# Rework of the last group's tail: closing work spread over Vector, GpSimd and Scalar engines, with the Scalar and Tensor orders of the final passes rearranged

A Trainium2 kernel in raw Bass, reviewed for correctness before it was run.

## The reference

~~~python
import numpy as np
import jax
import jax.numpy as jnp
def _softmax(x, axis=-1):
    return jax.nn.softmax(x, axis=axis)
def _gelu(x):
    return jax.nn.gelu(x, approximate=True)
def _silu(x):
    return jax.nn.silu(x)
def _sigmoid(x):
    return jax.nn.sigmoid(x)
def _layernorm(x, axis=-1, eps=1e-05):
    m = jnp.mean(x, axis=axis, keepdims=True)
    v = jnp.var(x, axis=axis, keepdims=True)
    return (x - m) / jnp.sqrt(v + eps)
def _scatter_add(tgt, idx, src, axis=0):
    return tgt.at[idx].add(src)
def _segment_sum(src, seg, n):
    return jax.ops.segment_sum(src, seg, n)
kernel_name = 'mk_xattn_ffn_d1_seqx_r4_727180'
def setup_inputs(seed: int=0):
    np.random.seed(seed)
    _w = jnp.asarray
    def _rec_inputs():
        import jax
        import jax.numpy as jnp
        _rk = jax.random.key(seed)
        x = 7.22e-05 + 1 * jax.random.normal(jax.random.fold_in(_rk, 1), (64, 256, 256), jnp.float32)
        _lenS = 256 - jax.random.randint(jax.random.fold_in(_rk, 7), (64,), 0, max(1, 256 // 4) + 1, jnp.int32)
        _lenS2 = 120 - jax.random.randint(jax.random.fold_in(_rk, 8), (64,), 0, max(1, 120 // 4) + 1, jnp.int32)
        _ctx_1024P = jax.random.normal(jax.random.fold_in(_rk, 11), (64, 16, 256), jnp.float32)
        _ctx_1024c = jax.random.dirichlet(jax.random.fold_in(_rk, 511), 0.3 * jnp.ones((16,), jnp.float32), (64, 120))
        _ctx_1024t = jnp.einsum('bsk,bkd->bsd', _ctx_1024c, _ctx_1024P)
        _ctx_1024t = _ctx_1024t * jax.lax.rsqrt(jnp.mean(jnp.square(_ctx_1024t)) + 1e-12) * 0.953939
        ctx_1024 = 4.13588e-05 + 0.999923 * (_ctx_1024t + 0.3 * jax.random.normal(jax.random.fold_in(_rk, 611), (64, 120, 256), jnp.float32))
        _validS = jnp.arange(256)[None, :] < _lenS[:, None]
        _validS2 = jnp.arange(120)[None, :] < _lenS2[:, None]
        _causal = jnp.tril(jnp.ones((256, 256), dtype=bool))
        mask_Bx1xS2_bk0 = jnp.logical_not(jnp.broadcast_to(_validS2[:, None, :], (64, 1, 120)))
        return (x, ctx_1024, mask_Bx1xS2_bk0)
    x, ctx_1024, mask_Bx1xS2_bk0 = _rec_inputs()
    def _L0_xattn_setup():
        import jax, jax.numpy as jnp
        import numpy as np
        B, S, E, H = (4, 512, 256, 16)
        DH = E // H
        def _make_heads(v, n_heads):
            b, n, e = v.shape
            return jnp.moveaxis(v.reshape(b, n, n_heads, e // n_heads), -2, 0)
        key = jax.random.key(seed)
        k1, k2, k3, k4, k5 = jax.random.split(key, 5)
        return {'query': jax.random.normal(k1, (B, S, E), dtype=jnp.float32), 'key': jax.random.normal(k2, (B, S, E), dtype=jnp.float32), 'value': jax.random.normal(k3, (B, S, E), dtype=jnp.float32), 'mask': jax.random.randint(k4, (B, 1, S), 0, 2).astype(bool), 'W_out': jax.random.normal(k5, (E, E), dtype=jnp.float32) / np.sqrt(E), 'scale': jnp.asarray(1.0, dtype=jnp.float32), 'log_C': jnp.asarray(np.log(10.0), dtype=jnp.float32)}
    _L0_xattn_all = _L0_xattn_setup()
    _L0_xattn_in = {k: v for k, v in _L0_xattn_all.items() if k in ('W_out', 'scale', 'log_C')}
    del _L0_xattn_all
    def _L0_ffn_setup():
        import jax, jax.numpy as jnp
        import numpy as np
        B, S, DIM = (4, 1024, 256)
        BASE_COUPLING = 0.1
        NUM_CYCLES = 3
        def _gelu(x):
            return jax.nn.gelu(x, approximate=False)
        def _coupling_net(h, w1, b1, w2, b2, w3, b3, w4, b4):
            h = _gelu(h @ w1 + b1)
            h = _gelu(h @ w2 + b2)
            h = _gelu(h @ w3 + b3)
            return jax.nn.sigmoid(h @ w4 + b4)
        def _global_net(h, w1, b1, w2, b2, w3, b3):
            h = _gelu(h @ w1 + b1)
            h = _gelu(h @ w2 + b2)
            return jax.nn.sigmoid(h @ w3 + b3)
        def _twist(x):
            o_r, o_i, p_r, p_i = jnp.split(x, 4, axis=-1)
            return jnp.concatenate([p_r, -p_i, -o_r, o_i], axis=-1)
        key = jax.random.key(seed)
        ks = jax.random.split(key, 9)
        d = DIM
        def w(k, fan_in, fan_out):
            return jax.random.normal(k, (fan_in, fan_out), dtype=jnp.float32) / np.sqrt(fan_in).astype(np.float32)
        inp = {'x': jax.random.normal(ks[0], (B, S, d), dtype=jnp.float32)}
        cn_dims = [(d, d), (d, d // 2), (d // 2, d // 4), (d // 4, 1)]
        for i, (a, b) in enumerate(cn_dims):
            inp[f'cn_w{i + 1}'] = w(ks[1 + i], a, b)
            inp[f'cn_b{i + 1}'] = jnp.zeros((b,), dtype=jnp.float32)
        gc_dims = [(d, d // 2), (d // 2, d // 4), (d // 4, 1)]
        for i, (a, b) in enumerate(gc_dims):
            inp[f'gc_w{i + 1}'] = w(ks[5 + i], a, b)
            inp[f'gc_b{i + 1}'] = jnp.zeros((b,), dtype=jnp.float32)
        inp['adaptive_range'] = jnp.full((1,), 0.2, dtype=jnp.float32)
        return inp
    _L0_ffn_all = _L0_ffn_setup()
    _L0_ffn_in = {k: v for k, v in _L0_ffn_all.items() if k in ('cn_w1', 'cn_b1', 'cn_w2', 'cn_b2', 'cn_w3', 'cn_b3', 'cn_w4', 'cn_b4', 'gc_w1', 'gc_b1', 'gc_w2', 'gc_b2', 'gc_w3', 'gc_b3', 'adaptive_range')}
    del _L0_ffn_all
    return {'x': x, 'ctx_1024': ctx_1024, 'mask_Bx1xS2_bk0': mask_Bx1xS2_bk0, 'L0_xattn_W_out': _L0_xattn_in['W_out'], 'L0_xattn_scale': _L0_xattn_in['scale'], 'L0_xattn_log_C': _L0_xattn_in['log_C'], 'L0_ffn_cn_w1': _L0_ffn_in['cn_w1'], 'L0_ffn_cn_b1': _L0_ffn_in['cn_b1'], 'L0_ffn_cn_w2': _L0_ffn_in['cn_w2'], 'L0_ffn_cn_b2': _L0_ffn_in['cn_b2'], 'L0_ffn_cn_w3': _L0_ffn_in['cn_w3'], 'L0_ffn_cn_b3': _L0_ffn_in['cn_b3'], 'L0_ffn_cn_w4': _L0_ffn_in['cn_w4'], 'L0_ffn_cn_b4': _L0_ffn_in['cn_b4'], 'L0_ffn_gc_w1': _L0_ffn_in['gc_w1'], 'L0_ffn_gc_b1': _L0_ffn_in['gc_b1'], 'L0_ffn_gc_w2': _L0_ffn_in['gc_w2'], 'L0_ffn_gc_b2': _L0_ffn_in['gc_b2'], 'L0_ffn_gc_w3': _L0_ffn_in['gc_w3'], 'L0_ffn_gc_b3': _L0_ffn_in['gc_b3'], 'L0_ffn_adaptive_range': _L0_ffn_in['adaptive_range']}
def reference(x, ctx_1024, mask_Bx1xS2_bk0, L0_xattn_W_out, L0_xattn_scale, L0_xattn_log_C, L0_ffn_cn_w1, L0_ffn_cn_b1, L0_ffn_cn_w2, L0_ffn_cn_b2, L0_ffn_cn_w3, L0_ffn_cn_b3, L0_ffn_cn_w4, L0_ffn_cn_b4, L0_ffn_gc_w1, L0_ffn_gc_b1, L0_ffn_gc_w2, L0_ffn_gc_b2, L0_ffn_gc_w3, L0_ffn_gc_b3, L0_ffn_adaptive_range):
    import jax
    import jax.numpy as jnp
    def _L0_xattn_ref(query, key, value, mask, W_out, scale, log_C):
        import jax, jax.numpy as jnp
        import numpy as np
        B, S, E, H = (4, 512, 256, 16)
        DH = E // H
        def _make_heads(v, n_heads):
            b, n, e = v.shape
            return jnp.moveaxis(v.reshape(b, n, n_heads, e // n_heads), -2, 0)
        q = _make_heads(query, H)
        k = _make_heads(key, H)
        v = _make_heads(value, H)
        d_k = q.shape[-1]
        u = jnp.einsum('hbqd,hbkd->hbqk', q, k) * scale / np.sqrt(d_k)
        logits = jnp.tanh(u) * jnp.exp(log_C)
        logits = jnp.where(mask, -jnp.inf, logits)
        attn = jax.nn.softmax(logits, axis=-1)
        out_heads = jnp.einsum('hbqk,hbkd->hbqd', attn, v)
        out = jnp.moveaxis(out_heads, 0, -2).reshape(query.shape)
        return out @ W_out.T
    def _L0_ffn_ref(x, cn_w1, cn_b1, cn_w2, cn_b2, cn_w3, cn_b3, cn_w4, cn_b4, gc_w1, gc_b1, gc_w2, gc_b2, gc_w3, gc_b3, adaptive_range):
        import jax, jax.numpy as jnp
        import numpy as np
        B, S, DIM = (4, 1024, 256)
        BASE_COUPLING = 0.1
        NUM_CYCLES = 3
        def _gelu(x):
            return jax.nn.gelu(x, approximate=False)
        def _coupling_net(h, w1, b1, w2, b2, w3, b3, w4, b4):
            h = _gelu(h @ w1 + b1)
            h = _gelu(h @ w2 + b2)
            h = _gelu(h @ w3 + b3)
            return jax.nn.sigmoid(h @ w4 + b4)
        def _global_net(h, w1, b1, w2, b2, w3, b3):
            h = _gelu(h @ w1 + b1)
            h = _gelu(h @ w2 + b2)
            return jax.nn.sigmoid(h @ w3 + b3)
        def _twist(x):
            o_r, o_i, p_r, p_i = jnp.split(x, 4, axis=-1)
            return jnp.concatenate([p_r, -p_i, -o_r, o_i], axis=-1)
        global_context = x.mean(axis=1, keepdims=True)
        gf = _global_net(global_context, gc_w1, gc_b1, gc_w2, gc_b2, gc_w3, gc_b3)
        out = x
        for _ in range(NUM_CYCLES):
            tf = _coupling_net(out, cn_w1, cn_b1, cn_w2, cn_b2, cn_w3, cn_b3, cn_w4, cn_b4)
            combined = 0.7 * gf + 0.3 * tf
            coupling = BASE_COUPLING + adaptive_range * (combined - 0.5) * 2.0
            out = out + coupling * _twist(out)
        return out
    x = x + _L0_xattn_ref(_layernorm(x, axis=-1), ctx_1024, ctx_1024, mask_Bx1xS2_bk0, L0_xattn_W_out, L0_xattn_scale, L0_xattn_log_C)
    x = x + _L0_ffn_ref(_layernorm(x, axis=-1), L0_ffn_cn_w1, L0_ffn_cn_b1, L0_ffn_cn_w2, L0_ffn_cn_b2, L0_ffn_cn_w3, L0_ffn_cn_b3, L0_ffn_cn_w4, L0_ffn_cn_b4, L0_ffn_gc_w1, L0_ffn_gc_b1, L0_ffn_gc_w2, L0_ffn_gc_b2, L0_ffn_gc_w3, L0_ffn_gc_b3, L0_ffn_adaptive_range)
    return x
_drawn_inputs = setup_inputs
def setup_inputs(seed=0):
    import zlib
    import numpy as np
    out = dict(_drawn_inputs(seed))
    spreads = {'L0_ffn_cn_b1': (0.0, 2.0),
     'L0_ffn_cn_b2': (0.0, 2.0),
     'L0_ffn_cn_b3': (0.0, 2.0),
     'L0_ffn_gc_b1': (0.0, 0.8),
     'L0_ffn_gc_b2': (0.0, 2.0)}
    factors = {'L0_ffn_cn_w1': 8.0,
     'L0_ffn_cn_w2': 8.0,
     'L0_ffn_cn_w3': 6.771,
     'L0_ffn_cn_w4': 7.833,
     'L0_ffn_gc_w1': 6.431,
     'L0_ffn_gc_w2': 6.558,
     'L0_ffn_gc_w3': 4.946}
    for name, (base, spread) in spreads.items():
        noise = np.random.default_rng([zlib.crc32(name.encode()), seed]).standard_normal(out[name].shape)
        drawn = base * np.exp(spread * noise) if base else spread * noise
        out[name] = jnp.asarray(drawn.astype(out[name].dtype))
    for name, factor in factors.items():
        out[name] = (out[name] * factor).astype(out[name].dtype)
    return out
~~~

## The kernel before

This version passed the check below.

Parts that the change does not touch are left out, as marked.

~~~python
from contextlib import ExitStack
import concourse.bass as bass
from concourse import mybir
ALU = mybir.AluOpType
ACT = mybir.ActivationFunctionType
AX = mybir.AxisListType
F32 = mybir.dt.float32
F16 = mybir.dt.float16
U8 = mybir.dt.uint8
P = 128
EPS = 1e-5
MASKED = -1e30
EXP_ROOM = 64.0
F_SCALE = 256.0
W_SCALE = 256.0
TINY = 1e-30
CT_LEAST = 1e-18
def xattn_ffn_kernel(nc, x, ctx, mask, W_out, scale, log_C,
                     cn_w1, cn_b1, cn_w2, cn_b2, cn_w3, cn_b3, cn_w4, cn_b4,
                     gc_w1, gc_b1, gc_w2, gc_b2, gc_w3, gc_b3, adaptive_range, out):
    NB, S, E = x.shape
    KEYS = ctx.shape[1]
    H, DH = 16, 16
    TT = S // P
    EK = E // P
    HALF = H // 2
    GROUPS4 = 4
    ROWS = 2 * DH
    HG = 4
    NG = H // HG
    SLOT = 2 * DH
    M2, M3 = cn_w2.shape[1], cn_w3.shape[1]
    G1, G2 = gc_w1.shape[1], gc_w2.shape[1]
    GROUP = 8
    CB = 2
    CT = CB * S
    CHUNKS = GROUP // CB
    CYCLES = 3
    PASSES = CYCLES * CHUNKS
    UPDATES = (CYCLES - 1) * CHUNKS
    LAG = 3
    XR = 16
    NLOAD = 4
    QR = 4
    VR = 4
    BANK = 512
    NGROUPS = NB // GROUP
    with ExitStack() as stack:
        def sb(name, shape, dt=F32):
            return stack.enter_context(nc.sbuf_tensor(name, shape, dt))
        def sem(name):
            return stack.enter_context(nc.semaphore(name))
# ... lines 53 to 103 left out
        SQ = 32
        QB = S // SQ
# ... lines 106 to 130 left out
        ct_least = sb("ct_least", [P, 1])
        ct_safe = sb("ct_safe", [P, 1])
        ct_neg = sb("ct_neg", [P, 1])
        ct_inv = sb("ct_inv", [P, 1])
        GT = TT * GROUP
        tok_th = sb("tok_th", [P, GT])
        tok_c = sb("tok_c", [P, CYCLES, GT])
        c12 = sb("c12", [P, GT])
        co_a2 = sb("co_a2", [P, GT])
        co_b2 = sb("co_b2", [P, GT])
        c3b2 = sb("c3b2", [P, GT])
        c3a2 = sb("c3a2", [P, GT])
        co_a3 = sb("co_a3", [P, GT])
        co_b3 = sb("co_b3", [P, GT])
        a3_r = sb("a3_r", [P, GT])
        b3_r = sb("b3_r", [P, GT])
        x_fac = sb("x_fac", [P, GT])
        x_add = sb("x_add", [P, GT])
        twisted = sb("twisted", [P, 2, TT, E])
        ps = stack.enter_context(nc.psum_tensor("ps", [P, 8, BANK], F32))
        ps_flat = ps[:].rearrange("p b n -> p (b n)")
        SCORE_BANK = 0
        PV_BANK = 4
        SIDE_BANK = 5
        TR_BANK = 6
        X_BANK = 7
        U_BANKS, V_BANKS = (0, 1), (2, 3)
        L2_BANKS = (4, 5)
        L3_BANK = TR_BANK
        SMALL_AT = S
        TOKEN_AT = S + 32
        L4_BANK = X_BANK
        L4_PAIR = (0, 1)
        def banks(first, n=1):
            return ps_flat[:, first * BANK:(first + n) * BANK]
        s_w, s_wt = sem("s_w"), sem("s_wt")
        s_mask = sem("s_mask")
# ... lines 168 to 197 left out
        s_uv = sem("s_uv")
        s_side = sem("s_side")
        s_h1 = sem("s_h1")
        s_l2, s_h2 = sem("s_l2"), sem("s_h2")
        s_l3, s_h3 = sem("s_l3"), sem("s_h3")
        s_l4, s_th = sem("s_l4"), sem("s_th")
        s_ct = sem("s_ct")
        s_mvu, s_upd = sem("s_mvu"), sem("s_upd")
        s_mvv, s_vupd = sem("s_mvv"), sem("s_vupd")
        s_ztok = sem("s_ztok")
        s_ttok = sem("s_ttok")
        s_row = [sem(f"s_row{n}") for n in range(2)]
        s_coef = sem("s_coef")
        s_tw, s_fac = sem("s_tw"), sem("s_fac")
        s_glob, s_gact, s_gcs = sem("s_glob"), sem("s_gact"), sem("s_gcs")
        s_ratio = sem("s_ratio")
        s_res = sem("s_res")
        s_end_tw_dve, s_end_tw_pool = sem("s_end_tw_dve"), sem("s_end_tw_pool")
        s_end_x, s_end_coef = sem("s_end_x"), sem("s_end_coef")
        COEFS = 16
        HIGH_AT = (2, 4)
        PARTS_FIRST = 2
        LOW_LAST = {2: ((0, 0), (0, 1)), 4: ((1, 0),), 7: ((1, 1),)}
        SIDE_PRODUCTS = {3: (0, 0, 4), 4: (0, 4, 6), 5: (1, 0, 4), 6: (1, 4, 6), 7: (2, 0, 4)}
        SIDE_OUT = {4: 0, 6: 1}
        END_TW_DVE, END_TW_POOL = (0, 2), (1, 3, 4, 5, 6, 7)
        LAST = NGROUPS - 1
        PART = GROUP // 2
        END_TOKEN_BANKS = (2, 3)
        COEFS_BOTH, COEFS_END = 8, 8
        N_PARITY, N_MASK, N_BIAS, N_MAX, N_WO, N_ROW, N_SPREAD = 2, 3, 6, 9, 10, 11, 12
        N_TWIST, N_CTOK, N_HIGH, N_SPLIT = 17, 24, 26, 28
        block = stack.enter_context(nc.Block())
        def col(ap):
            return ap.rearrange("(p a) -> p a", a=1)
        weight_loads = [
            (wo_in, W_out.rearrange("(k p) f -> p k f", p=P)),
            (w1, cn_w1.rearrange("(k p) f -> p k f", p=P)),
            (w2[:], cn_w2.rearrange("(k p) f -> p k f", p=P)),
            (w3[:], cn_w3),
            (w4col[0:M3, :], cn_w4), (w4col[M3:P, :], cn_w4),
            (g1[:], gc_w1.rearrange("(k p) f -> p k f", p=P)),
            (g2[:], gc_w2),
            (g3col[0:G2, :], gc_w3),
            (b1[:, 0:1], col(cn_b1[0:P])), (b1[:, 1:2], col(cn_b1[P:E])),
            (b2[:], col(cn_b2)),
            (b3[0:M3, :], col(cn_b3)), (b3[M3:P, :], col(cn_b3)),
            (gb1[:], col(gc_b1)),
            (gb2[0:G2, :], col(gc_b2)),
        ]
        scalar_loads = [(scal[:, n:n + 1], one.partition_broadcast(P))
                        for n, one in enumerate((scale, log_C, cn_b4, gc_b3, adaptive_range))]
        weight_loads += scalar_loads[2:]
        n_weights = 16 * (len(weight_loads) - 2)
        def slots():
            for i in range(-2, NB + LAG):
                yield "attention", i
                done = i - LAG
                if done >= 0 and (done + 1) % GROUP == 0:
                    yield "ffn", done // GROUP
        def end_source(n, t):
            return xy[:, (NB - GROUP + n) % XR, t * E:(t + 1) * E]
        def end_twisted(n, t):
            return v_t[:].rearrange("p k (b e) -> p (k b) e", e=TT * E)[:, n, t * E:(t + 1) * E]
        def end_x(n, t):
# ... lines 263 to 351 left out
        def _(eng):
# ... lines 353 to 397 left out
            def coefficients(g):
                done = COEFS * g
                for parity_row in s_row:
                    eng.wait_ge(parity_row, 16 * CB * TT * (UPDATES // 2) * (g + 1))
                eng.wait_ge(s_gcs, g + 1)
                eng.wait_ge(s_tw, TT * GROUP * g)
                eng.wait_ge(s_fac, TT * GROUP * g)
                first = g * GROUP % XR
                def step(needs, out, *args, scalar=False):
                    nonlocal count
                    eng.wait_ge(s_coef, done + needs)
                    (eng.tensor_scalar if scalar else eng.tensor_tensor)(out, *args).then_inc(s_coef, 1)
                    count += 1
# ... lines 411 to 505 left out
            for n in END_TW_POOL:
                eng.wait_ge(s_end_coef, COEFS_END * (n // PART) + 6)
                eng.wait_ge(s_mvu, EK * (UPDATES * LAST + CHUNKS + n % CHUNKS + 1))
                for t in range(TT):
                    one = t * GROUP + n
                    eng.tensor_scalar(end_twisted(n, t), end_source(n, t),
                                      neg2[:, (NB - GROUP + n) % XR, t:t + 1], b3_r[:, one:one + 1],
                                      ALU.add, ALU.mult).then_inc(s_end_tw_pool, 1)
        @block.vector
        def _(eng):
# ... lines 516 to 647 left out
            def side_out(g, m):
                eng.wait_ge(s_vec0, N_SPLIT)
                eng.wait_ge(s_sl1, EK * g + m + 1)
                if g:
                    eng.wait_ge(s_vupd, EK * (CHUNKS * (g - 1) + 1))
                    eng.wait_ge(s_mvu, EK * (UPDATES * (g - 1) + CHUNKS + 1))
                eng.tensor_scalar(v_t[:, m, 0:CT], banks(SIDE_BANK), uv_scale[:, 0:1], None, ALU.mult).then_inc(s_side, 1)
            def straight_first_out(g, m):
# ... lines 656 to 662 left out
            def update_both(g, p):
# ... lines 664 to 678 left out
                for b in range(CB):
                    eng.scalar_tensor_tensor(move_u[:, :, b * S:(b + 1) * S], *shifted(turn, chunk, b, v_t)).then_inc(s_mvu, 1)
                eng.wait_ge(s_mvv, CB * (number + 1))
                for b in range(CB):
                    one = slice(chunk * CT + b * S, chunk * CT + (b + 1) * S)
                    eng.wait_ge(s_mvu, CB * turn + b + 1)
                    eng.scalar_tensor_tensor(f_t[:, :, one], move_u[:, :, b * S:(b + 1) * S], ct_safe[:, 0:1], f_t[:, :, one],
                                             ALU.mult, ALU.add).then_inc(s_upd, 1)
                eng.scalar_tensor_tensor(v_t[:, :, tok], move_v[:], ct_neg[:, 0:1], v_t[:, :, tok],
                                         ALU.mult, ALU.add).then_inc(s_vupd, EK)
            def update_u(g, p):
                chunk = slot_of(p)[1]
                turn, number = UPDATES * g + p, CHUNKS * g + chunk
                tok = slice(chunk * CT, (chunk + 1) * CT)
                eng.wait_ge(s_th, turn + 1)
                move = move_v if p % 2 else move_u
                eng.wait_ge(s_vupd, EK * CHUNKS * (g + 1))
                eng.wait_ge(s_h1, EK * (PASSES * g + p + 1))
                eng.wait_ge(s_upd, EK * (turn if p == CHUNKS else turn - 1))
                for b in range(CB):
                    eng.scalar_tensor_tensor(move[:, :, b * S:(b + 1) * S], *shifted(turn, chunk, b, v_t)).then_inc(s_mvu, 1)
                if by_block(p):
                    eng.wait_ge(s_mvu, CB * (turn + 1))
                    for m in range(EK):
                        eng.scalar_tensor_tensor(f_t[:, m, tok], move[:, m, :], ct_safe[:, 0:1], f_t[:, m, tok],
                                                 ALU.mult, ALU.add).then_inc(s_upd, 1)
                else:
                    for b in range(CB):
                        one = slice(chunk * CT + b * S, chunk * CT + (b + 1) * S)
                        eng.wait_ge(s_mvu, CB * turn + b + 1)
                        eng.scalar_tensor_tensor(f_t[:, :, one], move[:, :, b * S:(b + 1) * S], ct_safe[:, 0:1],
                                                 f_t[:, :, one], ALU.mult, ALU.add).then_inc(s_upd, 1)
            def combine(b):
                eng.wait_ge(s_fac, TT * (b + 1))
                eng.wait_ge(s_tw, TT * (b + 1))
                q = E // 4
                y = xy[:, b % XR, :].rearrange("p (t a q) -> p t a q", t=TT, q=q)
                other = twisted[:, b % 2].rearrange("p t (a q) -> p t a q", q=q)
                eng.tensor_tensor(y[:, :, 0:4:3, :], y[:, :, 0:4:3, :], other[:, :, 2:0:-1, :], ALU.add).then_inc(s_res, 1)
                eng.tensor_tensor(y[:, :, 1:3, :], y[:, :, 1:3, :], other[:, :, 3::-3, :], ALU.subtract).then_inc(s_res, 1)
            def end_combine(n):
                if n in END_TW_DVE:
                    eng.wait_ge(s_end_tw_dve, TT * (END_TW_DVE.index(n) + 1))
                else:
                    eng.wait_ge(s_end_tw_pool, TT * (END_TW_POOL.index(n) + 1))
                eng.wait_ge(s_end_x, TT * (n + 1))
                q = E // 4
                y = xy[:, (NB - GROUP + n) % XR, :].rearrange("p (t a q) -> p t a q", t=TT, q=q)
                x_part = f_t[:].rearrange("p k (b t a q) -> p (k b) t a q", t=TT, a=4, q=q)[:, n]
                other = v_t[:].rearrange("p k (b t a q) -> p (k b) t a q", t=TT, a=4, q=q)[:, n]
                eng.tensor_tensor(y[:, :, 0:4:3, :], x_part[:, :, 0:4:3, :], other[:, :, 2:0:-1, :], ALU.add) \
                   .then_inc(s_res, 1)
                eng.tensor_tensor(y[:, :, 1:3, :], x_part[:, :, 1:3, :], other[:, :, 3::-3, :], ALU.subtract) \
                   .then_inc(s_res, 1)
            late = []
            for kind, i in slots():
                if kind == "attention":
                    new, nxt, here, old = ahead_in_slot(i), i + 1, i - 1, i - 2
                    if i == -2:
                        stats(0)
                        attention_constants()
                        stats(1)
                    if 0 <= here < NB:
                        attn_out(here, 0)
                    if 0 <= nxt < NB:
                        queries_out(nxt)
                    if new is not None and 2 <= new < NB:
                        stats(new)
                    if not after_ffn(i):
                        for b in late[:1]:
                            combine(b)
                    if place(i) in HIGH_AT:
                        high_half((i - LAG) // GROUP, HIGH_AT.index(place(i)))
                    if 0 <= nxt < NB:
                        keys_out(nxt)
# ... lines 754 to 779 left out
                else:
# ... lines 781 to 792 left out
                    for p in range(CHUNKS):
                        update_both(i, p)
                    for p in range(CHUNKS, UPDATES):
                        update_u(i, p)
                    late = list(range(i * GROUP, (i + 1) * GROUP))
            def end_coefficients(half):
                done = COEFS_END * half
                some = slice(half * PART, (half + 1) * PART)
                first = LAST * GROUP % XR + half * PART
                def part(buf):
                    return buf.rearrange("p (t b) -> p t b", b=GROUP)[:, :, some]
                by_batch = c_batch[:, some].unsqueeze(1).to_broadcast([P, TT, PART])
                neg_mean = neg2[:, first:first + PART, :].rearrange("p b t -> p t b")
                c3 = part(tok_c[:, CYCLES - 1, :])
                eng.wait_ge(s_coef, COEFS * LAST + COEFS_BOTH)
                eng.wait_ge(s_ttok, LAST + half + 1)
                eng.tensor_scalar(c3, part(tok_th[:]), c_tok[:, 0:1], None, ALU.mult).then_inc(s_end_coef, 1)
                eng.wait_ge(s_end_coef, done + 1)
                eng.tensor_tensor(c3, c3, by_batch, ALU.add).then_inc(s_end_coef, 1)
                eng.wait_ge(s_end_coef, done + 2)
                eng.tensor_tensor(part(c3b2[:]), c3, part(co_b3[:]), ALU.mult).then_inc(s_end_coef, 1)
                eng.tensor_tensor(part(c3a2[:]), c3, part(co_a3[:]), ALU.mult).then_inc(s_end_coef, 1)
                eng.wait_ge(s_end_coef, done + 3)
                eng.tensor_tensor(part(a3_r[:]), part(co_a3[:]), part(c3b2[:]), ALU.subtract).then_inc(s_end_coef, 1)
                eng.wait_ge(s_end_coef, done + 4)
                eng.tensor_tensor(part(b3_r[:]), part(co_b3[:]), part(c3a2[:]), ALU.add).then_inc(s_end_coef, 1)
                eng.wait_ge(s_end_coef, done + 5)
                eng.tensor_scalar(part(x_fac[:]), part(a3_r[:]), 1.0, None, ALU.add).then_inc(s_end_coef, 1)
                eng.tensor_tensor(part(x_add[:]), part(a3_r[:]), neg_mean, ALU.mult).then_inc(s_end_coef, 1)
            eng.wait_ge(s_mvu, EK * UPDATES * NGROUPS)
            end_coefficients(0)
            eng.wait_ge(s_end_coef, 6)
            for n in END_TW_DVE:
                for t in range(TT):
                    one = t * GROUP + n
                    eng.tensor_scalar(end_twisted(n, t), end_source(n, t),
                                      neg2[:, (NB - GROUP + n) % XR, t:t + 1], b3_r[:, one:one + 1],
                                      ALU.add, ALU.mult).then_inc(s_end_tw_dve, 1)
            end_coefficients(1)
            for n in range(GROUP):
                end_combine(n)
        @block.scalar
        def _(eng):
            eng.wait_ge(s_scal, 32)
            eng.activation(clip[:], scal[:, 1:2], ACT.Exp).then_inc(s_act0, 1)
            def tanh(b, n):
                eng.wait_ge(s_score, 2 * b + n + 1)
                if b >= 2:
                    eng.wait_ge(s_pv, 2 * (b - 2) + n + 1)
                eng.activation(probs[:, b % 2, n * HALF:(n + 1) * HALF, :].rearrange("k h q -> k (h q)"),
                               banks(SCORE_BANK, 4)[0:KEYS, :], ACT.Tanh, scale=u_scale[0:KEYS, 0:1]).then_inc(s_tanh, 1)
            def exp(b, n):
                eng.wait_ge(s_tanh, 2 * b + n + 1)
                p = probs[:, b % 2, n * HALF:(n + 1) * HALF, :].rearrange("k h q -> k (h q)")
                eng.activation(p, p, ACT.Exp, scale=clip[0:KEYS, 0:1], bias=exp_bias[:, b:b + 1]).then_inc(s_exp, 1)
            def features(b):
                eng.wait_ge(s_ftr, b + 1)
                if b >= GROUP:
                    g, chunk = b // GROUP, b % GROUP // CB
                    eng.wait_ge(s_h1, EK * (PASSES * (g - 1) + (CYCLES - 1) * CHUNKS + chunk + 1))
                    eng.wait_ge(s_glob, 3 * g)
                at = b % GROUP
                for k in range(EK):
                    eng.activation(f_t[:, k, at * S:(at + 1) * S], banks(TR_BANK)[:, k * S:(k + 1) * S],
                                   ACT.Identity, scale=F_SCALE, accum_out=f_sum[:, k, at:at + 1]).then_inc(s_ft, 1)
            def gelu1(g, p, halves=range(EK)):
                (cyc, chunk), n = slot_of(p), PASSES * g + p
                if n >= 2:
                    eng.wait_ge(s_l2, n - 1)
                for m in halves:
                    if cyc == 0 and chunk == 0:
                        eng.wait_ge(s_w, n_weights)
                        eng.wait_ge(s_u0, EK * g + m + 1)
# ... lines 866 to 869 left out
                    else:
                        eng.wait_ge(s_upd, EK * (UPDATES * g + p - CHUNKS) + (m + 1 if by_block(p - CHUNKS) else EK))
                        source, by = f_t[:, m, chunk * CT:(chunk + 1) * CT], 1.0
                    eng.activation(h1[:, p % 2, m, :], source, ACT.Gelu, bias=b1[:, m:m + 1], scale=by) \
                       .then_inc(s_h1, 1)
            def twisted_out(g, chunk, m):
                tok = slice(chunk * CT, (chunk + 1) * CT)
                eng.wait_ge(s_vec0, N_SPLIT)
                if g:
                    eng.wait_ge(s_upd, EK * (UPDATES * (g - 1) + CHUNKS + chunk + 1))
                eng.wait_ge(s_vl1, EK * ((CHUNKS - 1) * g + chunk - 1) + m + 1)
                source = banks(SIDE_BANK) if (chunk, m) == (1, 0) else banks(V_BANKS[m])
                eng.activation(v_t[:, m, tok], source, ACT.Identity, scale=uv_scale[:, 0:1]).then_inc(s_uv, 1)
            def straight_out(g, chunk, m):
                tok = slice(chunk * CT, (chunk + 1) * CT)
                eng.wait_ge(s_flo, EK * (CHUNKS * g + chunk + 1))
                eng.wait_ge(s_ul1, EK * (CHUNKS * g + chunk) + m + 1)
                eng.activation(f_t[:, m, tok], banks(U_BANKS[m]), ACT.Identity, scale=uv_scale[:, 0:1]).then_inc(s_uv, 1)
            def gelu2(g, p):
                n = PASSES * g + p
                eng.wait_ge(s_l2, n + 1)
                if n >= 2:
                    eng.wait_ge(s_l3, n - 1)
                eng.activation(h2[:, p % 2, :], banks(L2_BANKS[p % 2]), ACT.Gelu, bias=b2[:, 0:1]).then_inc(s_h2, 1)
            def gelu3(g, p):
                n = PASSES * g + p
                eng.wait_ge(s_l3, n + 1)
                if p < 2:
                    if g:
                        eng.wait_ge(s_ztok, CHUNKS * g)
                elif p - 2 < UPDATES:
                    eng.wait_ge(s_l4, UPDATES * g + p - 1)
                else:
                    eng.wait_ge(s_ztok, CHUNKS * g + p - 1 - UPDATES)
                eng.activation(h3[:, p % 2, :], banks(L3_BANK)[:, 0:S], ACT.Gelu, bias=b3[:, 0:1]).then_inc(s_h3, 1)
            def tanh4(g, p):
                turn = UPDATES * g + p
                eng.wait_ge(s_l4, turn + 1)
                if turn >= 2:
                    eng.wait_ge(s_mvu, EK * (turn - 1))
                    eng.wait_ge(s_row[turn % 2], 16 * CB * TT * (turn // 2))
                    before, cyc_before = (turn - 2) // UPDATES, (turn - 2) % UPDATES // CHUNKS
                    if cyc_before == 0:
                        eng.wait_ge(s_mvv, EK * (CHUNKS * before + (turn - 2) % UPDATES + 1))
                source = ps[:, L4_PAIR[0]:L4_PAIR[1] + 1, 0:S] if paired(p) else ps[:, L4_BANK, :].rearrange("p (b s) -> p b s", b=CB)
                eng.activation(coup[:, turn % 2, :].rearrange("p (b s) -> p b s", b=CB), source, ACT.Tanh, scale=0.5,
                               bias=half_b4[:, 0:1]).then_inc(s_th, 1)
            def end_token_tanh(half):
                some = slice(half * PART, (half + 1) * PART)
                eng.wait_ge(s_ztok, CHUNKS * LAST + (half + 1) * CHUNKS // 2)
                eng.wait_ge(s_coef, COEFS * LAST)
                eng.activation(tok_th[:].rearrange("p (t b) -> p t b", b=GROUP)[:, :, some],
                               banks(END_TOKEN_BANKS[half])[:, 0:GT].rearrange("p (t b) -> p t b", b=GROUP)[:, :, some],
                               ACT.Tanh, scale=0.5, bias=half_b4[:, 0:1]).then_inc(s_ttok, 1)
            def end_x_part(n):
                eng.wait_ge(s_end_coef, COEFS_END * (n // PART + 1))
                eng.wait_ge(s_h1, EK * (PASSES * LAST + (CYCLES - 1) * CHUNKS + n % CHUNKS + 1))
                for t in range(TT):
                    one = t * GROUP + n
                    eng.activation(end_x(n, t), end_source(n, t), ACT.Identity, scale=x_fac[:, one:one + 1],
                                   bias=x_add[:, one:one + 1]).then_inc(s_end_x, 1)
            def token_tanh(g):
                eng.wait_ge(s_ztok, CHUNKS * (g + 1))
                eng.wait_ge(s_coef, COEFS * g)
                eng.activation(tok_th[:], banks(TR_BANK)[:, TOKEN_AT:TOKEN_AT + GT], ACT.Tanh, scale=0.5,
                               bias=half_b4[:, 0:1]).then_inc(s_ttok, 1)
            eng.wait_ge(s_vec0, N_BIAS)
            for kind, i in slots():
                if kind == "attention":
                    first = i >= GROUP + LAG and (i - LAG) % GROUP == 0
                    last = i >= LAG and (i - LAG + 1) % GROUP == 0
                    if 0 <= i < NB and not first:
                        tanh(i, 0)
                    if 0 <= i - 1 < NB and not first:
                        exp(i - 1, 1)
                    if i == 0:
                        exp(i, 0)
                    if 0 <= i < NB and not first:
                        tanh(i, 1)
                    if 0 < i < NB:
                        exp(i, 0)
                    if 0 <= i - LAG < NB:
                        features(i - LAG)
                    if last and i < NB:
                        exp(i, 1)
                else:
                    early = i * GROUP + GROUP + LAG
                    glob = banks(TR_BANK)[:, SMALL_AT:SMALL_AT + 3 * GROUP]
                    eng.wait_ge(s_glob, 3 * i + 1)
                    eng.activation(gh1[:], glob[:, 0:GROUP], ACT.Gelu, bias=gb1[:, 0:1], scale=1.0 / (S * F_SCALE)) \
                       .then_inc(s_gact, 1)
                    gelu1(i, 0)
# ... lines 962 to 970 left out
                    eng.activation(gth[:], glob[:, 2 * GROUP:3 * GROUP], ACT.Tanh, scale=0.5,
                                   bias=half_gb3[:, 0:1]).then_inc(s_gact, 1)
                    gelu1(i, 1, [1])
                    gelu3(i, 0)
# ... lines 975 to 977 left out
                    tanh4(i, 0)
                    gelu2(i, 1)
                    twisted_out(i, 2, 1)
                    gelu3(i, 1)
                    gelu1(i, 2, [0])
                    tanh4(i, 1)
# ... lines 984 to 986 left out
                    twisted_out(i, 3, 0)
                    gelu2(i, 2)
                    twisted_out(i, 3, 1)
                    gelu3(i, 2)
                    gelu1(i, 3, [0])
                    tanh4(i, 2)
                    straight_out(i, 3, 0)
                    gelu1(i, 3, [1])
                    gelu1(i, 4)
                    gelu2(i, 3)
                    straight_out(i, 3, 1)
                    gelu3(i, 3)
                    gelu1(i, 5, [0])
                    gelu2(i, 4)
                    tanh4(i, 3)
                    gelu1(i, 5, [1])
                    for p in range(CHUNKS + 1, PASSES + 1):
                        if CHUNKS - 1 < p - 2 < UPDATES:
                            tanh4(i, p - 2)
                        if p <= UPDATES:
                            gelu3(i, p - 1)
                            gelu1(i, p + 1)
                            gelu2(i, p)
                        else:
                            if p + 1 < PASSES:
                                gelu1(i, p + 1)
                            if p < PASSES:
                                gelu2(i, p)
                            gelu3(i, p - 1)
                            if early < NB and p >= PASSES - 2 and p < PASSES:
                                tanh(early, p - PASSES + 2)
                            if i == LAST and p == PASSES - 1:
                                end_token_tanh(0)
                    if i < LAST:
                        token_tanh(i)
            end_x_part(0)
            end_token_tanh(1)
            for n in range(1, GROUP):
                end_x_part(n)
        @block.tensor
        def _(eng):
            eng.wait_ge(s_pool0, 3)
            eng.wait_ge(s_vec0, N_MASK)
            eng.transpose(banks(TR_BANK)[0:KEYS, 0:NB], mask_f[:], ident[0:NB, 0:NB]).then_inc(s_pe0, 1)
            for _ in range(7):
                eng.matmul(banks(X_BANK)[:, 0:P], ident[:], ident[:], start=True, stop=True)
            def keep_busy(n):
                for _ in range(n):
                    eng.matmul(banks(SIDE_BANK)[:, 0:P], ident[:], ident[:], start=True, stop=True)
            def transpose_w_out():
                eng.wait_ge(s_wt, 32)
                for k in range(EK):
                    for m in range(EK):
                        last = eng.transpose(banks(X_BANK)[:, k * E + m * P:k * E + (m + 1) * P],
                                             wo_in[:, m, k * P:(k + 1) * P], ident[:])
                last.then_inc(s_pe0, 1)
            def largest_beside():
                eng.wait_ge(s_vec0, N_MAX)
# ... lines 1045 to 1050 left out
            def queries(b):
                eng.wait_ge(s_qhat, 2 * (b + 1))
                if b == 0:
                    eng.wait_ge(s_vec0, N_BIAS)
                elif after_ffn(b - 1):
                    eng.wait_ge(s_ttok, groups_before(b - 1))
                elif b >= LAG + 2:
                    eng.wait_ge(s_ft, 2 * (b - LAG - 1))
                else:
# ... lines 1060 to 1072 left out
            def scores(b, n):
                eng.wait_ge(s_qt, b + 1)
                eng.wait_ge(s_kt, b + 1)
                if n == 0 and after_ffn(b):
                    eng.wait_ge(s_th, UPDATES * groups_before(b))
                    eng.wait_ge(s_uv, uv_done(groups_before(b), 0))
                elif 2 * b + n:
# ... lines 1080 to 1087 left out
            def weighted_values(b, n):
                eng.wait_ge(s_exp, 2 * b + n + 1)
                eng.wait_ge(s_va[b % VR], 16 * (b // VR + 1))
                if after_ffn(b + 1) and n == 0:
                    eng.wait_ge(s_h2, PASSES * groups_before(b + 1) - 1)
                if 2 * b + n:
                    eng.wait_ge(s_ot, 2 * b + n)
# ... lines 1095 to 1101 left out
            def project(b, t):
                eng.wait_ge(s_oft, b + 1)
                if t == 0:
# ... lines 1105 to 1108 left out
                    if after_ffn(b + 2):
                        eng.wait_ge(s_th, UPDATES * groups_before(b + 2))
                for k in range(EK):
                    last = eng.matmul(banks(X_BANK)[:, t * E:(t + 1) * E], of_t[:, k, t * P:(t + 1) * P],
# ... lines 1113 to 1126 left out
            PRODUCTS = [(w, f, k) for w, f in ((0, 0), (1, 0), (0, 1)) for k in range(EK)]
            def layer1_side(g, block, first, end):
                number, m = CHUNKS * g + block // EK, block % EK
                halves = f_hl[:, number % 2]
                if first == 0:
# ... lines 1132 to 1135 left out
                    elif g:
                        eng.wait_ge(s_h2, PASSES * g)
                for n in range(first, end):
                    w, f, k = PRODUCTS[n]
# ... lines 1140 to 1157 left out
            def layer1_straight(g, chunk, m):
# ... lines 1159 to 1164 left out
                else:
                    eng.wait_ge(s_h1, EK * (PASSES * g + chunk - 1) + m + 1)
                    eng.wait_ge(s_uv, uv_done(g, chunk - 2) + EK + m + 1)
                for n, (w, f, k) in enumerate(PRODUCTS):
                    last = eng.matmul(banks(U_BANKS[m]), w1_hl[:, w, k, m * P:(m + 1) * P], halves[:, f, k, :],
                                      start=(n == 0), stop=(n == len(PRODUCTS) - 1))
                last.then_inc(s_ul1, 1)
            def layer2(g, p, halves=range(EK)):
                n = PASSES * g + p
                bank = L2_BANKS[p % 2]
# ... lines 1175 to 1185 left out
                if halves[-1] == EK - 1:
                    last.then_inc(s_l2, 1)
            def layer3(g, p):
                n = PASSES * g + p
                eng.wait_ge(s_h2, n + 1)
# ... lines 1191 to 1197 left out
            def layer4(g, p):
                turn = UPDATES * g + p
                eng.wait_ge(s_h3, PASSES * g + p + 1)
                if p == 0:
                    eng.wait_ge(s_y, min(GROUP * g + GROUP + LAG - 2, NB))
# ... lines 1203 to 1214 left out
                last.then_inc(s_l4, 1)
            def token_output(g, p):
                chunk, n = slot_of(p)[1], PASSES * g + p
                eng.wait_ge(s_h3, n + 1)
# ... lines 1219 to 1239 left out
            for kind, i in slots():
# ... lines 1241 to 1281 left out
                else:
# ... lines 1283 to 1289 left out
                    global_net(i, 1)
                    layer2(i, 0)
                    global_net(i, 2)
                    layer1_straight(i, 1, 1)
                    layer3(i, 0)
                    layer1_twisted(i, 2, 0)
                    layer4(i, 0)
                    layer2(i, 1)
                    layer1_twisted(i, 2, 1)
                    layer3(i, 1)
                    layer1_straight(i, 2, 0)
                    layer4(i, 1)
                    layer1_straight(i, 2, 1)
                    layer1_twisted(i, 3, 0)
                    layer2(i, 2)
                    layer1_twisted(i, 3, 1)
                    layer3(i, 2)
                    layer1_straight(i, 3, 0)
                    layer4(i, 2)
                    layer1_straight(i, 3, 1)
                    layer2(i, 3)
                    layer2(i, 4, [0])
                    layer3(i, 3)
                    layer2(i, 4, [1])
                    for p in range(CHUNKS + 1, PASSES + 2):
                        if p - 2 < UPDATES:
                            layer4(i, p - 2)
                        if UPDATES < p < PASSES:
                            layer2(i, p)
                        if p - 2 >= UPDATES:
                            token_output(i, p - 2)
                        if p - 1 < PASSES:
                            layer3(i, p - 1)
                        if p <= UPDATES:
                            layer2(i, p)
                        if early < NB:
                            if p == PASSES - 2:
                                scores(early, 0)
                            if p == PASSES - 1:
                                scores(early, 1)
                            if p == PASSES:
                                weighted_values(early - 1, 0)
_INS = ['x', 'ctx_1024', 'mask_Bx1xS2_bk0', 'L0_xattn_W_out', 'L0_xattn_scale', 'L0_xattn_log_C',
        'L0_ffn_cn_w1', 'L0_ffn_cn_b1', 'L0_ffn_cn_w2', 'L0_ffn_cn_b2', 'L0_ffn_cn_w3', 'L0_ffn_cn_b3',
        'L0_ffn_cn_w4', 'L0_ffn_cn_b4', 'L0_ffn_gc_w1', 'L0_ffn_gc_b1', 'L0_ffn_gc_w2', 'L0_ffn_gc_b2',
        'L0_ffn_gc_w3', 'L0_ffn_gc_b3', 'L0_ffn_adaptive_range']
def kernel(**inputs):
    import numpy as _np
    import concourse.bacc as _bacc
    from concourse import mybir as _mybir
    from concourse.bass_utils import run_bass_kernel_spmd as _run
    nc = _bacc.Bacc("TRN2", target_bir_lowering=False, num_devices=1)
    arrays, args = {}, []
    for name in _INS:
        a = _np.ascontiguousarray(inputs[name])
        a = a.reshape(a.shape or (1,))
        arrays[f"in_{name}_dram"] = a
        args.append(nc.dram_tensor(f"in_{name}_dram", a.shape, _mybir.dt.from_np(a.dtype), kind="ExternalInput").ap())
    shape = tuple(inputs['x'].shape)
    args.append(nc.dram_tensor("out_0_dram", shape, _mybir.dt.float32, kind="ExternalOutput").ap())
    xattn_ffn_kernel(nc, *args)
# ... lines 1351 to 1353 left out
~~~

## The change

The change shortens the end of the kernel, where only the last group's closing work remains. The eight twisted products are divided over three engines, with a new coefficient `tw_add` so that ScalarE can form `x * b3_r + b3_r * neg_mean` as one activation. ScalarE takes the first half's token tanh and the first x parts before the last passes end, and VectorE combines batches 0 and 1 before the second half's coefficients. TensorE gets a hand-written order for the last passes, so that the token outputs of the first half come before `layer2` of the last pass.

~~~diff
--- before.py
+++ after.py
@@ -145,8 +145,9 @@
         a3_r = sb("a3_r", [P, GT])
         b3_r = sb("b3_r", [P, GT])
         x_fac = sb("x_fac", [P, GT])
         x_add = sb("x_add", [P, GT])
+        tw_add = sb("tw_add", [P, GT])
         twisted = sb("twisted", [P, 2, TT, E])
         ps = stack.enter_context(nc.psum_tensor("ps", [P, 8, BANK], F32))
         ps_flat = ps[:].rearrange("p b n -> p (b n)")
         SCORE_BANK = 0
@@ -212,20 +213,21 @@
         s_glob, s_gact, s_gcs = sem("s_glob"), sem("s_gact"), sem("s_gcs")
         s_ratio = sem("s_ratio")
         s_res = sem("s_res")
         s_end_tw_dve, s_end_tw_pool = sem("s_end_tw_dve"), sem("s_end_tw_pool")
+        s_end_tw_act = sem("s_end_tw_act")
         s_end_x, s_end_coef = sem("s_end_x"), sem("s_end_coef")
         COEFS = 16
         HIGH_AT = (2, 4)
         PARTS_FIRST = 2
         LOW_LAST = {2: ((0, 0), (0, 1)), 4: ((1, 0),), 7: ((1, 1),)}
         SIDE_PRODUCTS = {3: (0, 0, 4), 4: (0, 4, 6), 5: (1, 0, 4), 6: (1, 4, 6), 7: (2, 0, 4)}
         SIDE_OUT = {4: 0, 6: 1}
-        END_TW_DVE, END_TW_POOL = (0, 2), (1, 3, 4, 5, 6, 7)
+        END_TW_DVE, END_TW_POOL, END_TW_ACT = (0, 2, 6), (1, 3, 4, 5), (7,)
         LAST = NGROUPS - 1
         PART = GROUP // 2
         END_TOKEN_BANKS = (2, 3)
-        COEFS_BOTH, COEFS_END = 8, 8
+        COEFS_BOTH, COEFS_END = 8, 9
         N_PARITY, N_MASK, N_BIAS, N_MAX, N_WO, N_ROW, N_SPREAD = 2, 3, 6, 9, 10, 11, 12
         N_TWIST, N_CTOK, N_HIGH, N_SPLIT = 17, 24, 26, 28
         block = stack.enter_context(nc.Block())
         def col(ap):
@@ -718,10 +720,12 @@
                 eng.tensor_tensor(y[:, :, 1:3, :], y[:, :, 1:3, :], other[:, :, 3::-3, :], ALU.subtract).then_inc(s_res, 1)
             def end_combine(n):
                 if n in END_TW_DVE:
                     eng.wait_ge(s_end_tw_dve, TT * (END_TW_DVE.index(n) + 1))
-                else:
+                elif n in END_TW_POOL:
                     eng.wait_ge(s_end_tw_pool, TT * (END_TW_POOL.index(n) + 1))
+                else:
+                    eng.wait_ge(s_end_tw_act, TT * (END_TW_ACT.index(n) + 1))
                 eng.wait_ge(s_end_x, TT * (n + 1))
                 q = E // 4
                 y = xy[:, (NB - GROUP + n) % XR, :].rearrange("p (t a q) -> p t a q", t=TT, q=q)
                 x_part = f_t[:].rearrange("p k (b t a q) -> p (k b) t a q", t=TT, a=4, q=q)[:, n]
@@ -818,19 +822,26 @@
                 eng.tensor_tensor(part(b3_r[:]), part(co_b3[:]), part(c3a2[:]), ALU.add).then_inc(s_end_coef, 1)
                 eng.wait_ge(s_end_coef, done + 5)
                 eng.tensor_scalar(part(x_fac[:]), part(a3_r[:]), 1.0, None, ALU.add).then_inc(s_end_coef, 1)
                 eng.tensor_tensor(part(x_add[:]), part(a3_r[:]), neg_mean, ALU.mult).then_inc(s_end_coef, 1)
+                eng.wait_ge(s_end_coef, done + 6)
+                eng.tensor_tensor(part(tw_add[:]), part(b3_r[:]), neg_mean, ALU.mult).then_inc(s_end_coef, 1)
             eng.wait_ge(s_mvu, EK * UPDATES * NGROUPS)
-            end_coefficients(0)
-            eng.wait_ge(s_end_coef, 6)
-            for n in END_TW_DVE:
+            def end_twisted_part(n):
+                eng.wait_ge(s_end_coef, COEFS_END * (n // PART) + 6)
                 for t in range(TT):
                     one = t * GROUP + n
                     eng.tensor_scalar(end_twisted(n, t), end_source(n, t),
                                       neg2[:, (NB - GROUP + n) % XR, t:t + 1], b3_r[:, one:one + 1],
                                       ALU.add, ALU.mult).then_inc(s_end_tw_dve, 1)
+            end_coefficients(0)
+            end_twisted_part(0)
+            end_combine(0)
+            end_twisted_part(2)
+            end_combine(1)
             end_coefficients(1)
-            for n in range(GROUP):
+            end_twisted_part(6)
+            for n in range(2, GROUP):
                 end_combine(n)
         @block.scalar
         def _(eng):
             eng.wait_ge(s_scal, 32)
@@ -927,8 +938,15 @@
                 for t in range(TT):
                     one = t * GROUP + n
                     eng.activation(end_x(n, t), end_source(n, t), ACT.Identity, scale=x_fac[:, one:one + 1],
                                    bias=x_add[:, one:one + 1]).then_inc(s_end_x, 1)
+            def end_twisted_act(n):
+                eng.wait_ge(s_end_coef, COEFS_END * (n // PART + 1))
+                eng.wait_ge(s_mvu, EK * (UPDATES * LAST + CHUNKS + n % CHUNKS + 1))
+                for t in range(TT):
+                    one = t * GROUP + n
+                    eng.activation(end_twisted(n, t), end_source(n, t), ACT.Identity, scale=b3_r[:, one:one + 1],
+                                   bias=tw_add[:, one:one + 1]).then_inc(s_end_tw_act, 1)
             def token_tanh(g):
                 eng.wait_ge(s_ztok, CHUNKS * (g + 1))
                 eng.wait_ge(s_coef, COEFS * g)
                 eng.activation(tok_th[:], banks(TR_BANK)[:, TOKEN_AT:TOKEN_AT + GT], ACT.Tanh, scale=0.5,
@@ -1006,24 +1024,30 @@
                         if p <= UPDATES:
                             gelu3(i, p - 1)
                             gelu1(i, p + 1)
                             gelu2(i, p)
+                        elif i == LAST and p == PASSES - 1:
+                            gelu3(i, p - 1)
+                            end_token_tanh(0)
+                            end_x_part(0)
+                            gelu2(i, p)
+                            end_x_part(1)
                         else:
                             if p + 1 < PASSES:
                                 gelu1(i, p + 1)
                             if p < PASSES:
                                 gelu2(i, p)
                             gelu3(i, p - 1)
                             if early < NB and p >= PASSES - 2 and p < PASSES:
                                 tanh(early, p - PASSES + 2)
-                            if i == LAST and p == PASSES - 1:
-                                end_token_tanh(0)
                     if i < LAST:
                         token_tanh(i)
-            end_x_part(0)
+            end_x_part(2)
             end_token_tanh(1)
-            for n in range(1, GROUP):
+            for n in range(3, GROUP):
                 end_x_part(n)
+            for n in END_TW_ACT:
+                end_twisted_act(n)
         @block.tensor
         def _(eng):
             eng.wait_ge(s_pool0, 3)
             eng.wait_ge(s_vec0, N_MASK)
@@ -1310,9 +1334,9 @@
                     layer2(i, 3)
                     layer2(i, 4, [0])
                     layer3(i, 3)
                     layer2(i, 4, [1])
-                    for p in range(CHUNKS + 1, PASSES + 2):
+                    for p in range(CHUNKS + 1, PASSES + 2 if i < LAST else PASSES - 1):
                         if p - 2 < UPDATES:
                             layer4(i, p - 2)
                         if UPDATES < p < PASSES:
                             layer2(i, p)
@@ -1328,8 +1352,16 @@
                             if p == PASSES - 1:
                                 scores(early, 1)
                             if p == PASSES:
                                 weighted_values(early - 1, 0)
+                    if i == LAST:
+                        token_output(i, PASSES - 4)
+                        layer3(i, PASSES - 2)
+                        token_output(i, PASSES - 3)
+                        layer2(i, PASSES - 1)
+                        token_output(i, PASSES - 2)
+                        layer3(i, PASSES - 1)
+                        token_output(i, PASSES - 1)
 _INS = ['x', 'ctx_1024', 'mask_Bx1xS2_bk0', 'L0_xattn_W_out', 'L0_xattn_scale', 'L0_xattn_log_C',
         'L0_ffn_cn_w1', 'L0_ffn_cn_b1', 'L0_ffn_cn_w2', 'L0_ffn_cn_b2', 'L0_ffn_cn_w3', 'L0_ffn_cn_b3',
         'L0_ffn_cn_w4', 'L0_ffn_cn_b4', 'L0_ffn_gc_w1', 'L0_ffn_gc_b1', 'L0_ffn_gc_w2', 'L0_ffn_gc_b2',
         'L0_ffn_gc_w3', 'L0_ffn_gc_b3', 'L0_ffn_adaptive_range']
~~~

## The check

The check is the build for the chip, then a run in the instruction-level simulator with its race detector on. The run must end, and the outputs must be finite and agree with the reference within bounds. The ways it can end:

A. it passes
B. a data race: two accesses to the same memory (SBUF, PSUM or DRAM) that nothing orders, a PSUM bank conflict among them
C. a semaphore race: a wait that different increments can meet, or an increment or clear that is not ordered with a wait and can change what the wait sees
D. deadlock or hang: instructions wait on each other for ever, whether the build finds the cycle, the simulator stops, or the run times out
E. NaN or inf turns up in an output or on the way
F. wrong values: finite, but they differ from the reference by more than the check allows
G. a read of memory that was never written or still holds another tile's data, or an access out of bounds
H. the build refuses the kernel: no space, an operand or instruction that the hardware rules do not allow, or a check of the builder such as low-precision accumulation
I. the chip stops the program with an error

## The review, before the run

The constants are CHUNKS 4, PASSES 12, UPDATES 8, LAST 7, TT 2 and EK 2.

**TensorE order and `s_ztok` (least trust).** For the last group the loop is now `range(CHUNKS + 1, PASSES - 1)`, so p runs from 5 to 10. The body still holds `if p - 2 >= UPDATES: token_output(i, p - 2)`. At p = 10 that issues `token_output(7, 8)`, followed by `layer3(7, 9)`.

After the loop the first new line is `token_output(i, PASSES - 4)`, which is pass 8 again. The tail order is therefore tok 8, layer3 9, tok 8, layer3 10, tok 9, layer2 11, tok 10, layer3 11, tok 11.

The body of `token_output` is partly left out. The waits `CHUNKS * g + p - 1 - UPDATES` and `CHUNKS * (g + 1)` imply one `s_ztok` increment per call. The last group should take `s_ztok` from 28 to 32. It now reads 29 after tok 8, 30 after the repeat, 31 after tok 9, 32 after tok 10 and 33 after tok 11.

The repeat writes the same values. `h3[:, 0]` is not replaced until `gelu3(10)`, which waits for `layer3(10)`, later in TensorE order. The extra count is what does harm:

- `end_token_tanh(0)` waits for 28 + 2 = 30 and reads batches 0 to 3 in bank 2. The repeat of pass 8 already meets 30, while tok 9 (batches 2 and 3) makes the 31st increment. The preceding `gelu3(10)` waits on `layer3(10)`, which is issued before tok 9. Nothing orders the tok 9 writes before this read.
- `end_token_tanh(1)` waits for 32, which tok 10 meets. Tok 11 writes batches 6 and 7 of bank 3 and itself waits for `gelu3(11)`. ScalarE goes from `gelu3(11)` through `end_x_part(2)` to the tanh without waiting for tok 11.

Both are unordered TensorE writes against ScalarE reads of the same PSUM bank and partitions. The Trainium skill's PSUM page says the hardware does not arbitrate that pair and asks for a semaphore guard. In simulated time the few small matmuls probably finish during `gelu3(10)` or `end_x_part(2)`, so the values may come out right. A detector that goes by guaranteed ordering should still report the pair.

**`h3` reuse.** `gelu3(11)` needs tok 9 finished and its wait of 30 is also early. Its `s_l3` wait covers `layer3(11)`, issued after tok 9, so this is safe.

**Deadlock.** `end_x_part(0)` now sits before `gelu2(11)` and waits for `s_end_coef` 9. VectorE needs `s_ttok` 8, from the tanh just before, and `s_coef` 120 from GpSimd. Neither needs `gelu2(11)`. `end_combine(1)` needs `s_end_x` 4, which follows `layer2(11)`, with no dependence back on VectorE. No cycle found.

**`s_end_coef`.** Each half makes nine increments. `b3_r` is the sixth, and `tw_add` waits `done + 6`. GpSimd and `end_twisted_part` wait for 6 or 15; ScalarE waits for 9 or 18. These are correct.

**Twisted split.** (0, 2, 6), (1, 3, 4, 5) and (7,) cover all eight once. VectorE issues 0, 2, 6, matching `END_TW_DVE.index(n)`. `end_twisted_act(7)` waits for `s_mvu` 128, so the last reads of that `v_t` chunk are over.

**`xy` and `f_t`.** `end_combine` overwrites `xy` only after both readers have counted. ScalarE issues x parts in order 0 to 7, so `TT * (n + 1)` holds. Their `f_t` areas were last read by `gelu1(8)` to `gelu1(11)`, and `end_x_part` waits on `s_h1` for the one that read its chunk.

**Numerics.** `b3_r * x + b3_r * neg_mean` equals `(x + neg_mean) * b3_r` up to rounding.

**Space.** `tw_add` adds 64 bytes per partition, and there is one more semaphore. The whole budget is not shown, but this is small.

A 8, B 79, C 4, D 2, E 0, F 4, G 1, H 2, I 0.

Forecast: B

## The result

The version failed with a data race.

~~~text
PsumBankConflict: PSUM bank conflict (core 0): Activation READ(ps) and the earlier PE WRITE(ps) both use PSUM bank 2, partitions 0-31, and nothing orders them: the earlier instruction is PE instruction #4333 and engine Activation is only synchronized with PE instructions through #4331. Two engines may not access one 2048-byte PSUM bank within the same 32-partition quadrant at the same time, reads included and whether or not their bytes overlap (here partitions 0-127 on PE and 0-127 on Activation): the bank is one single-ported RAM per partition and the hardware does not arbitrate. On trn2 the NEFF runs to completion and NRT reports TRAINIUM_NC_ERROR_TYPE_PSUM_COLLISION (NRT_EXEC_COMPLETED_WITH_ERR, code 1004), a colliding read can return corrupted data and a colliding Activation or DVE write is mostly dropped; measured for every pairing of a PE write, an Activation read or write and a DVE read or write in one block, clean across quadrants and across banks. Order the two with a semaphore wait, or put them on different banks. (neuron-cc's scheduler fences such pairs, in a pass concourse does not run; Tile serializes the accesses to each PSUM bank.)
Prior Instruction I-16755 :  PE Matmult out=[dt.float32@ps_set+1034:[[4096, 128], [1, 2]]] in=[dt.float32@w4rep_set:[[256, 128], [128, 2]], dt.float32@h3_set+384:[[512, 128], [1, 128]]] start_tensor_calc=True stop_tensor_calc=True tile_size=(128, 128) tile_position=(0, 0)  update:S[s_ztok]++1
Current Instruction I-9893 : ACT Activation wait:S[s_coef]>=112 out=[dt.float32@tok_th_set:[[16, 128], [8, 2], [1, 4]]] in=[dt.float32@ps_set+1024:[[4096, 128], [8, 2], [1, 4]], dt.float32@half_b4_set:[[1, 128], [1, 1]], 0.5, 0] func=ActivationFunctionType.Tanh  update:S[s_ttok]++1
~~~

## The repair

A later version passed the same check. Against the failing version:

~~~diff
--- before.py
+++ after.py
@@ -1348,19 +1348,18 @@
                             layer2(i, p)
                         if early < NB:
                             if p == PASSES - 2:
                                 scores(early, 0)
                             if p == PASSES - 1:
                                 scores(early, 1)
                             if p == PASSES:
                                 weighted_values(early - 1, 0)
                     if i == LAST:
-                        token_output(i, PASSES - 4)
                         layer3(i, PASSES - 2)
                         token_output(i, PASSES - 3)
                         layer2(i, PASSES - 1)
                         token_output(i, PASSES - 2)
                         layer3(i, PASSES - 1)
                         token_output(i, PASSES - 1)
 _INS = ['x', 'ctx_1024', 'mask_Bx1xS2_bk0', 'L0_xattn_W_out', 'L0_xattn_scale', 'L0_xattn_log_C',
         'L0_ffn_cn_w1', 'L0_ffn_cn_b1', 'L0_ffn_cn_w2', 'L0_ffn_cn_b2', 'L0_ffn_cn_w3', 'L0_ffn_cn_b3',
         'L0_ffn_cn_w4', 'L0_ffn_cn_b4', 'L0_ffn_gc_w1', 'L0_ffn_gc_b1', 'L0_ffn_gc_w2', 'L0_ffn_gc_b2',
~~~

## Why

**The fault.** Two lines issue the same token output for the last group, where `i` is 7. The shortened loop `range(CHUNKS + 1, PASSES + 2 if i < LAST else PASSES - 1)` runs p from 5 to 10. At p = 10 its body takes `if p - 2 >= UPDATES:` and calls `token_output(i, p - 2)`, which is pass 8. After the loop, the first new line, `token_output(i, PASSES - 4)`, is pass 8 again.

The repeat writes the same values. The harm is that it also raises `s_ztok`. With one increment per call, which the waits imply, the semaphore starts this group at 28:

| call | failing version | repaired version |
|---|---|---|
| pass 8 (loop) | 29 | 29 |
| pass 8 (repeat) | 30 | – |
| pass 9 | 31 | 30 |
| pass 10 | 32 | 31 |
| pass 11 | 33 | 32 |

`end_token_tanh(0)` waits for `CHUNKS * LAST + (half + 1) * CHUNKS // 2`, which is 30. That number stands for passes 8 and 9, but the repeat of pass 8 already meets it.

**The message.** The reader takes `ps_set+1024`, the first column of bank 2, in two runs of four columns, and writes `tok_th` with function Tanh. Its wait of 112 is `COEFS * LAST`. This is `end_token_tanh(0)`.

The writer's output starts at `ps_set+1034`. That is column 10 of bank 2, or t = 1 and batch 2, two columns wide. Its stationary operand is `h3_set+384`. With 256 tokens per parity, that is parity 1, second token half. The last group's odd-pass token write to batches 2 and 3 is pass 9, and the matmul carries `s_ztok` ++1.

The message puts Activation's synchronisation at PE #4331, and the write is #4333. This fits the code. `gelu3(i, p - 1)` before the tanh waits for `layer3` of pass 10, which TensorE issues just before pass 9's token output. That output has one matmul for each of the two token halves, so the writer is the second. The `s_ztok` wait, met by the repeat, reaches only an earlier point.

**The repair.** It deletes `token_output(i, PASSES - 4)` and nothing else. The 30th increment then belongs to pass 9. The Trainium skill's TensorE page says matmuls complete in program order, so that increment also covers pass 8 and the first half of pass 9. This cures the fault: the wait again names the write it needs. The rest of the change stayed as it was and passed. That includes the new loop bound, `tw_add`, `COEFS_END` at 9, the three-way twisted split and the rearranged ScalarE order.

**A second exposure, not reported.** In the failing version `end_token_tanh(1)` waits for 32, which pass 10 would meet. Pass 11's output would be unordered against that read. The same deletion removes this, because 32 then belongs to pass 11.

**Not settled.** The body of `token_output` is largely left out, so one increment per call rests on the waits and on the printed matmul. The message calls the write the earlier access. It does not show that the tanh ever took wrong numbers.

## On a chip

It could do harm: the Trainium skill's PSUM page says a TensorE write and a ScalarE read of one bank and quadrant at the same time raise `PSUM_COLLISION` and mostly return wrong data, and a tanh that ran before pass 9's write would read old columns. Whether the two would meet depends on timing that nothing shown measures, since `gelu3` of pass 10 stands before the tanh and gives the matmuls time to finish.

## The review in hindsight

The review was right in letter and cause. The deciding step was to run the shortened loop to its last trip: "At p = 10 that issues `token_output(7, 8)`", then to set the first line after the loop beside it, "which is pass 8 again". It then wrote out `s_ztok` from 28 to 33 and found that the wait for 30 no longer stood for pass 9.

It also looked for another path that might order the pair. It found that `gelu3(10)` waits on `layer3(10)`, "which is issued before tok 9". That matches the message, which puts ScalarE's knowledge of PE two instructions short of the write.

It separated harmless values from the harmful count, and it predicted that a checker going by guaranteed order would object even if the timing happened to work. Its second pair, pass 11 against `end_token_tanh(1)`, is not in the message shown.

## What to carry to other kernels

When the last trips of a loop are written out by hand, list the calls of the last trip kept in the loop next to the first hand-written ones, since a body that works on `p - 2` and `p - 1` may already have done them. A repeated call that writes identical data can still break ordering through its semaphore increment: later waits for at least a given count can be met one call early, and the run need not hang. Tabulate the count after each call and check which write each wait value stands for; a final count above the expected one gives the repeat away.
